# A change to a kernel

A Trainium2 kernel in raw Bass. Each change is traced through the code before it is run; then its result is given, and at the end why.

## The inputs

From the reference program:

~~~python
kernel_name = 'mk_adj_preln_d2_adj_r2_4ad4a1'
~~~

The reference program's inputs, by name, type and shape:

~~~text
x: float32 [16, 512, 384]
adj: float32 [16, 512, 512]
L0_gnn_Wl: float32 [2, 384, 384]
L0_gnn_bl: float32 [2, 384]
L0_gnn_Ws: float32 [2, 384, 384]
L0_gnn_bs: float32 [2, 384]
L0_gnn_Wr: float32 [2, 384, 384]
L0_gnn_br: float32 [2, 384]
L0_gnn_ln_w: float32 [2, 384]
L0_gnn_ln_b: float32 [2, 384]
L1_gnn_W_left: float32 [2, 384, 384]
L1_gnn_W_right: float32 [2, 384, 384]
L1_gnn_W_lin: float32 [2, 384, 384]
L1_gnn_b_lin: float32 [2, 384]
L1_gnn_ln_a: float32 [2, 384]
L1_gnn_ln_b: float32 [2, 384]
~~~

## The kernel

This version passes the check below. Parts that the changes do not touch are left out, as marked.

~~~python
from contextlib import ExitStack
import concourse.bass as bass
from concourse import mybir
ALU = mybir.AluOpType
ACT = mybir.ActivationFunctionType
AX_X = mybir.AxisListType.X
F32 = mybir.dt.float32
F32R = mybir.dt.float32r
P = 128
LAYERS = 4
NORM_EPS, ATT_EPS, SOFT_EPS, EXP_EPS = 1e-5, 1e-10, 1e-12, 1e-3
MIN_COLS = 256
def sections(last):
    out = []
    for l in range(LAYERS):
        out += [("E", 0, l)] + [("R", 1, 1)] * (l == 2) + [("F", 0, l)] + [("X", 1, 0)] * (l == 0)
        out += [("H", 0, l), ("T", 1, l), ("K", 0, l), ("E", 1, l)]
        out += [("R", 0, l)] * (l % 2) + [("F", 1, l)]
        ahead = l == LAYERS - 1
        out += [("X", 0, 0)] * (ahead and not last) + [("H", 1, l)]
        out += [("T", 0, (l + 1) % LAYERS)] * (not (ahead and last)) + [("K", 1, l)]
    return out + [("R", 1, 3)]
AHEAD = [("X", 0, 0), ("T", 0, 0)]
SOFT, EXPL, BOTH = (0, 1), (2, 3), (0, 1, 2, 3)
class Signal:
    def __init__(self, ctx, nc, name, keys, step=1, ahead=0):
        self.sem = ctx.enter_context(nc.semaphore(name))
        self.index = {k: n for n, k in enumerate(keys)}
        assert len(self.index) == len(keys)
        self.turn, self.step, self.ahead = len(keys), step, ahead
    def credit(self, eng):
        if self.turn > self.ahead:
            eng.sem_inc(self.sem, (self.turn - self.ahead) * self.step)
    def at(self, it, key, back=0):
        return (it + 1) * (self.turn * self.step) + (self.index[key] + 1 - back) * self.step
def program(nc, x, adj, adj_t, wl, bl, ws, bs, wr, br, ln_w, ln_b, w_left, w_right, w_lin, b_lin, ln_a, ln_b2, norm_t, out):
    G, S, D = x.shape
    NT, NC, PAIRS = S // P, D // P, G // 2
    DX = D + 2
    SCALE = float(D) ** -0.5
    LOOP, LAST = sections(False), sections(True)
    DIAG = NT
    def keys(section, layers, n, loop=LOOP):
        return [(b, l, i) for s, b, l in loop if s == section and l in layers for i in range(n)]
    def jobs_of(s, b, l):
        soft = l in SOFT
        if s == "T":
            return [("T", b, l, c) for c in range(NC)]
        if s == "E" and soft:
            return [("U", b, l, t) for t in range(NT)]
        if s == "E":
            return [("M", b, l, i) for i in range(2 * NC)]
        if s == "F" and soft:
            return [("V", b, l, i) for i in range(2 * NT)]
        if s == "F":
            return [("V", b, l, 0), ("V", b, l, 1)] + [(k, b, l, t) for t in range(NT) for k in ("UL", "UR")]
        if s == "H" and soft:
            return [("HS", b, l, t) for t in range(NT)]
        if s == "H":
            return [("V", b, l, 2), ("V", b, l, 3)]
        if s == "K":
            return [("D", b, l, i) for i in range(NT + 1) if soft] + [("C", b, l, t) for t in range(NT)]
        return []
    jobs = [j for s in LOOP for j in jobs_of(*s)]
    bank_of = {j: n % 8 for n, j in enumerate(jobs)}
    def occupants(order):
        held, before = {}, {}
        for turn in (0, 1):
            for j in [j for s in (LOOP if turn == 0 else order) for j in jobs_of(*s)]:
                before[j] = held.get(bank_of[j])
                held[bank_of[j]] = (j, turn)
        return {j: (k[0], 1 - k[1]) for j, k in before.items() if k}
    V_KEYS = [(b, l, i) for k, b, l, i in jobs if k == "V"]
    with ExitStack() as ctx:
        def sb(name, shape, dt=F32):
            return ctx.enter_context(nc.sbuf_tensor(name, shape, dt))
        def signal(name, k, step=1, ahead=0):
            return Signal(ctx, nc, name, k, step, ahead)
        bank = [ctx.enter_context(nc.psum_tensor(f"bank{i}", [P, 512], F32)) for i in range(8)]
        xs = [sb(f"x{b}", [P, NT, D]) for b in range(2)]
        adjs = [sb(f"adj{b}", [P, NT, S]) for b in range(2)]
        adjt = [sb(f"adjT{b}", [P, NT, S]) for b in range(2)]
        hthi = [sb(f"hThi{b}", [P, NC, S], F32R) for b in range(2)]
        htlo = [sb(f"hTlo{b}", [P, NC, S], F32R) for b in range(2)]
        HRING = 2
# ... lines 86 to 90 left out
        athi = sb("attThi", [P, NT + 1, S], F32R)
        atlo = sb("attTlo", [P, NT + 1, S], F32R)
# ... lines 93 to 99 left out
        RING = 2
# ... lines 101 to 105 left out
        gb = sb("gb", [P, 2, D])
# ... lines 107 to 124 left out
        gb_in = signal("gb_in", [1, 3], 32)
        gbt_in = ctx.enter_context(nc.semaphore("gbT_in"))
        stored = [signal(f"stored{b}", ["o"], 16) for b in range(2)]
        full = {k: signal("full_" + k, [(b, l, i) for kk, b, l, i in jobs if kk == k], 1, NC * (k == "T"))
                for k in ("T", "U", "M", "V", "HS", "D", "C", "UL", "UR")}
        masks_done = ctx.enter_context(nc.semaphore("masks_done"))
        mask_step = ctx.enter_context(nc.semaphore("mask_step"))
        const_done = ctx.enter_context(nc.semaphore("const_done"))
        relu_done = signal("relu_done", keys("T", BOTH, NC), 1, NC)
# ... lines 134 to 137 left out
        exp_done = signal("exp_done", keys("F", BOTH, NT))
# ... lines 139 to 143 left out
        rec_done = signal("rec_done", keys("F", SOFT, 1))
        rec2_done = signal("rec2_done", keys("F", SOFT, 1))
        biased_done = signal("biased_done", V_KEYS)
        vhi_done = signal("vhi_done", V_KEYS)
        vlo_done = signal("vlo_done", V_KEYS)
        hs_done = signal("hs_done", keys("H", SOFT, NT))
        dhi_done = signal("dhi_done", keys("K", SOFT, NT + 1))
        dlo_done = signal("dlo_done", keys("K", SOFT, NT + 1))
        mhi_done = signal("mhi_done", keys("E", EXPL, 2 * NC))
        mlo_done = signal("mlo_done", keys("E", EXPL, 2 * NC))
        adjr_done = signal("adjR_done", keys("F", (2,), 1))
        adjl_done = signal("adjL_done", keys("F", EXPL, 1))
        adjl2_done = signal("adjL2_done", keys("F", EXPL, 1))
        right_done = signal("right_done", keys("F", EXPL, NT))
        left_done = signal("left_done", keys("F", EXPL, NT))
        scores_done = signal("scores_done", keys("F", EXPL, NT))
        weighted_done = signal("weighted_done", keys("F", EXPL, NT))
        ahi_done = signal("ahi_done", keys("F", EXPL, NT))
        alo_done = signal("alo_done", keys("F", EXPL, NT))
        rsum_done = signal("rsum_done", keys("K", EXPL, NT))
        rrec_done = signal("rrec_done", keys("K", EXPL, NT))
        ctx_done = signal("ctx_done", keys("K", SOFT, NT))
        ectx_done = signal("ectx_done", keys("K", EXPL, NT))
# ... lines 167 to 170 left out
        root_done = signal("root_done", keys("K", BOTH, 1))
# ... lines 172 to 174 left out
        norm_done = signal("norm_done", keys("K", BOTH, NT))
        gain_done = signal("gain_done", keys("R", BOTH, NT))
        affine_done = signal("affine_done", keys("R", BOTH, NT))
        resid_done = signal("resid_done", keys("R", BOTH, NT))
# ... lines 179 to 183 left out
        xroot_done = signal("xroot_done", x_one, 1, 1)
# ... lines 185 to 187 left out
        wlo_done = [signal(f"wlo_done{s}", [1, 2, 3, 0], 1, 1) for s in range(3)]
        empties = {"T": relu_done, "U": exp_done, "M": mlo_done, "V": biased_done, "HS": hs_done,
                   "D": dlo_done, "UL": left_done, "UR": right_done}
        def w_turn(it, l):
            return it - (l == 0)
        def h_turn(it, b, l):
            return it - ((b, l) == (0, 0))
        def turns(eng, run, own):
            for s in own:
                s.credit(eng)
            for s in AHEAD:
                run(*s, -1, None)
            with eng.Fori(0, PAIRS - 1) as it:
                for s in LOOP:
                    run(*s, it, False)
            for s in LAST:
                run(*s, PAIRS - 1, True)
        block = ctx.enter_context(nc.Block())
        @block.sync
        def _(sp):
            w_dram = lambda s, l: ((wl, wr, ws) if l < 2 else (w_left, w_right, w_lin))[s][l % 2].rearrange("(c p) o -> p c o", p=P)
            b_dram = lambda s, l: ((bl, br, bs) if l < 2 else (None, None, b_lin))[s][l % 2:l % 2 + 1, :].partition_broadcast(P)
            def load_w(s, l, it):
                sp.dma_start(wraw[:, s], w_dram(s, l)).then_inc(w_in[s].sem, 16)
            def load_bias(s, l):
                sp.dma_start(bias[:, s, :], b_dram(s, l)).then_inc(bias_in[s].sem, 16)
            def load_x(b, pair):
                sp.dma_start(xs[b][:, :, :], x[pair * 2 + b].rearrange("(t p) d -> p t d", p=P)).then_inc(x_in[b].sem, 16)
            def load_adj(b, pair):
                sp.dma_start(adjs[b][:, :, :], adj[pair * 2 + b].rearrange("(t p) s -> p t s", p=P)).then_inc(adj_in[b].sem, 16)
            def load_adjt(b, pair):
                sp.dma_start(adjt[b][:, :, :], adj_t[pair * 2 + b].rearrange("(t p) s -> p t s", p=P)).then_inc(adjt_in[b].sem, 16)
# ... lines 220 to 231 left out
            def run(s, b, l, it, last):
                nxt = (l + 1) % LAYERS
                if s == "E" and b == 0 and l in (0, 2):
                    prev = it - (l == 0)
                    sp.wait_ge(affine_done.sem, affine_done.at(prev, (1, 3 if l == 0 else 1, NT - 1)))
                    g_, b_ = (ln_w, ln_b) if l == 0 else (ln_a, ln_b2)
                    sp.dma_start(gb[:, 0, :], g_[1:2, :].partition_broadcast(P)).then_inc(gb_in.sem, 16)
                    sp.dma_start(gb[:, 1, :], b_[1:2, :].partition_broadcast(P)).then_inc(gb_in.sem, 16)
                if s == "F" and b == 0:
                    for w in range(3):
                        sp.wait_ge(whi_done[w].sem, whi_done[w].at(w_turn(it, l), l))
                        sp.wait_ge(wlo_done[w].sem, wlo_done[w].at(w_turn(it, l), l))
                        load_w(w, nxt, it)
                if s == "H" and b == 1:
                    if l in SOFT:
                        sp.wait_ge(hs_done.sem, hs_done.at(it, (1, l, NT - 1)))
                    else:
                        sp.wait_ge(biased_done.sem, biased_done.at(it, (1, l, NT - 1)))
                    for w in range(3):
                        if w == 2 or nxt in SOFT:
                            load_bias(w, nxt)
                if s == "H" and l == LAYERS - 1 and not last:
                    sp.wait_ge(right_done.sem, right_done.at(it, (b, l, NT - 1)))
                    load_adj(b, it + 1)
                    sp.wait_ge(left_done.sem, left_done.at(it, (b, l, NT - 1)))
                    sp.wait_ge(weighted_done.sem, weighted_done.at(it, (b, l, NT - 1)))
                    load_adjt(b, it + 1)
                if s == "R" and l == LAYERS - 1:
                    sp.wait_ge(resid_done.sem, resid_done.at(it, (b, l, NT - 1)))
                    sp.dma_start(out[it * 2 + b].rearrange("(t p) d -> p t d", p=P), xs[b][:, :, :]).then_inc(stored[b].sem, 16)
                    sp.wait_ge(stored[b].sem, stored[b].at(it, "o"))
                    if not last:
                        load_x(b, it + 1)
            with sp.Fori(0, PAIRS - 1) as it:
                for s in LOOP:
                    run(*s, it, False)
            for s in LAST:
                run(*s, PAIRS - 1, True)
        @block.tensor
        def _(pe):
            before = {False: occupants(LOOP), True: occupants(LAST)}
            def open_bank(job, it, last):
                if last is not None:
                    (k, b, l, i), turn = before[last][job]
                    s = empties[k] if k != "C" else ctx_done if l in SOFT else ectx_done
                    if not (k == "M" and job[0] in ("UL", "UR")):
                        pe.wait_ge(s.sem, s.at(it - turn, (b, l, i)))
                return bank[bank_of[job]]
            def split_product(dst, terms):
                total = 3 * len(terms)
                k = 0
                for shi, slo, rhi, rlo in terms:
                    for a, c in ((shi, rhi), (shi, rlo), (slo, rhi)):
                        ins = pe.matmul(dst, a, c, start=(k == 0), stop=(k == total - 1))
                        k += 1
                return ins
            def wait_h(b, l, it):
                pe.wait_ge(hthi_done.sem, hthi_done.at(h_turn(it, b, l), (b, l, NC - 1)))
                pe.wait_ge(htlo_done.sem, htlo_done.at(h_turn(it, b, l), (b, l, NC - 1)))
            def wait_w(s, l, it):
                pe.wait_ge(whi_done[s].sem, whi_done[s].at(w_turn(it, l), l))
                pe.wait_ge(wlo_done[s].sem, wlo_done[s].at(w_turn(it, l), l))
            def rows_times_w(job, b, t, s, it, last):
                dst = open_bank(job, it, last)
                cols = slice(t * P, (t + 1) * P)
                split_product(dst[:, 0:D], [(hthi[b][:, c, cols], htlo[b][:, c, cols], whi[:, s, c, :], wlo[:, s, c, :])
                                            for c in range(NC)]).then_inc(full[job[0]].sem, 1)
# ... lines 299 to 310 left out
                        ins.then_inc(full["T"].sem, 1)
# ... lines 312 to 327 left out
                                                  for c in range(NC)]).then_inc(full["M"].sem, 1)
# ... lines 329 to 358 left out
                        ins.then_inc(full["D"].sem, 1)
# ... lines 360 to 369 left out
                                                    for a, v in pairs]).then_inc(full["C"].sem, 1)
# ... lines 371 to 379 left out
                                                     for j in range(NT)]).then_inc(full["C"].sem, 1)
# ... lines 381 to 383 left out
        def source_of(kind, b, l, i):
            return bank[bank_of[(kind, b, l, i)]]
        @block.scalar
        def _(act):
            def split_w(s, l, it):
                act.wait_ge(w_in[s].sem, w_in[s].at(it, l))
                act.activation(whi[:, s], wraw[:, s], ACT.Copy).then_inc(whi_done[s].sem, 1)
            def value_hi(b, l, i, it):
                dst = vhi[:, i, :] if l in SOFT else linhi[:, i, 0:D]
                act.wait_ge(biased_done.sem, biased_done.at(it, (b, l, i)))
                act.activation(dst, biased[:, biased_done.index[(b, l, i)] % RING, :], ACT.Copy).then_inc(vhi_done.sem, 1)
            def att_hi(b, l, t, it):
                act.wait_ge(weighted_done.sem, weighted_done.at(it, (b, l, t)))
                act.activation(athi[:, t, :], e[:, t, :], ACT.Copy).then_inc(ahi_done.sem, 1)
            def run(s, b, l, it, last):
                soft = l in SOFT
                if s == "X" or (s, l) == ("R", 1):
                    ph = 0 if s == "X" else 1
                    act.wait_ge(xoff_done.sem, xoff_done.at(it, (b, ph)))
                    if s == "X":
                        pt = (0, 0) if b == 1 else (1, 3)
                        if last is not None:
                            act.wait_ge(relu_done.sem, relu_done.at(h_turn(it, *pt), (*pt, NC - 1)))
                            act.wait_ge(resid_done.sem, resid_done.at(it - b, (b, 3, NT - 1)))
                    for t in range(NT):
                        act.activation(n[:, t, :], xs[b][:, t, :], ACT.Identity, bias=xvec["off"][:, b, ph, t:t + 1],
                                       scale=xvec["root"][:, b, ph, t:t + 1]).then_inc(xnorm_done.sem, 1)
                if s == "T":
                    for c in range(NC):
                        act.wait_ge(full["T"].sem, full["T"].at(it, (b, l, c)))
                        act.wait_ge(hthi_done.sem, hthi_done.at(it, (b, l, c), HRING))
                        act.wait_ge(htlo_done.sem, htlo_done.at(it, (b, l, c), HRING))
                        if l % 2:
                            g = l // 2
                            act.activation(htf[:, relu_done.index[(b, l, c)] % HRING, :], source_of("T", b, l, c)[:, :], ACT.Relu, bias=gbt[:, g, 1, c:c + 1],
                                           scale=gbt[:, g, 0, c:c + 1]).then_inc(relu_done.sem, 1)
                        else:
                            act.activation(htf[:, relu_done.index[(b, l, c)] % HRING, :], source_of("T", b, l, c)[:, :], ACT.Relu).then_inc(relu_done.sem, 1)
                if s == "E" and not soft:
                    for i in range(2 * NC):
                        act.wait_ge(full["M"].sem, full["M"].at(it, (b, l, i)))
                        act.activation(mhi[:, i, :], source_of("M", b, l, i)[:, :], ACT.Copy).then_inc(mhi_done.sem, 1)
                if s == "E" and soft:
                    for t in range(NT):
                        act.wait_ge(nmax_done.sem, nmax_done.at(it, (b, l, t)))
                        if t == 0:
                            act.wait_ge(diag_done.sem, diag_done.at(it, (b, l, 0), 1))
                            act.wait_ge(alo_done.sem, alo_done.at(it - 1, (1, 3, NT - 1)))
                        act.activation(e[:, t, :], source_of("U", b, l, t)[:, :], ACT.Exp, bias=vecs["nmax"][:, b, l, t:t + 1],
                                       scale=SCALE, accum_out=vecs["esum"][:, b, l, t:t + 1]).then_inc(exp_done.sem, 1)
                if s == "F" and soft:
                    for i in range(2 * NT):
                        value_hi(b, l, i, it)
                if s == "F" and not soft:
                    value_hi(b, l, 0, it)
                    value_hi(b, l, 1, it)
                    for t in range(NT):
                        act.wait_ge(scores_done.sem, scores_done.at(it, (b, l, t)))
                        act.activation(e[:, t, :], e[:, t, :], ACT.Exp, scale=SCALE).then_inc(exp_done.sem, 1)
                        if t > 0:
                            att_hi(b, l, t - 1, it)
                if s == "H" and b == 1:
                    k, i = ("V", 2 * NT - 1) if soft else ("M", 2 * NC - 1)
                    act.wait_ge(full[k].sem, full[k].at(it, (b, l, i)))
                    split_w(0, (l + 1) % LAYERS, it)
                    split_w(1, (l + 1) % LAYERS, it)
                if s == "H" and not soft:
                    att_hi(b, l, NT - 1, it)
                    value_hi(b, l, 2, it)
                    value_hi(b, l, 3, it)
                if s == "K":
                    if b == 1:
                        k, i = ("HS", NT - 1) if soft else ("V", NT - 1)
                        act.wait_ge(full[k].sem, full[k].at(it, (b, l, i)))
                        split_w(2, (l + 1) % LAYERS, it)
                    if soft:
                        for i in range(NT + 1):
                            act.wait_ge(full["D"].sem, full["D"].at(it, (b, l, i)))
                            act.activation(athi[:, i, :], source_of("D", b, l, i)[:, :], ACT.Copy).then_inc(dhi_done.sem, 1)
                    else:
                        for t in range(NT):
                            act.wait_ge(rrec_done.sem, rrec_done.at(it, (b, l, t)))
                            act.activation(n[:, t, :], source_of("C", b, l, t)[:, 0:D], ACT.Copy,
                                           scale=vecs["rec"][:, b, l, t:t + 1]).then_inc(ectx_done.sem, 1)
                    act.wait_ge(off_done.sem, off_done.at(it, (b, l, 0)))
                    for t in range(NT):
                        act.activation(n[:, t, :], n[:, t, :], ACT.Identity, bias=vecs["off"][:, b, l, t:t + 1],
                                       scale=vecs["rs"][:, b, l, t:t + 1]).then_inc(norm_done.sem, 1)
            for s in range(3):
                split_w(s, 0, -1)
# ... lines 474 to 476 left out
        def _(dve):
            def add_bias(b, l, i, it):
                slot = i // NT if l in SOFT else 2
                dve.wait_ge(full["V"].sem, full["V"].at(it, (b, l, i)))
                if i % NT == 0:
                    dve.wait_ge(bias_in[slot].sem, bias_in[slot].at(w_turn(it, l), l))
                dve.wait_ge(vhi_done.sem, vhi_done.at(it, (b, l, i), RING))
                dve.wait_ge(vlo_done.sem, vlo_done.at(it, (b, l, i), RING))
                dve.tensor_tensor(biased[:, biased_done.index[(b, l, i)] % RING, :], source_of("V", b, l, i)[:, 0:D],
                                  bias[:, slot, :], ALU.add).then_inc(biased_done.sem, 1)
            def att_lo(b, l, t, it):
                dve.wait_ge(ahi_done.sem, ahi_done.at(it, (b, l, t)))
                dve.tensor_tensor(atlo[:, t, :], e[:, t, :], athi[:, t, :].bitcast(F32), ALU.subtract).then_inc(alo_done.sem, 1)
            def norm_x(b, ph, it):
                for t in range(NT):
                    dve.bn_stats(stats[:, t, :], xs[b][:, t, :]).then_inc(xstats_done.sem, 1)
                dve.wait_ge(xstats_done.sem, xstats_done.at(it, (b, ph, NT - 1)))
                dve.tensor_copy(carrier[:, :], stats[:, NT - 1, 0:1])
                for t in range(NT):
                    dve.bn_aggr(xmv[:, b, ph, t, :], stats[:, t, :]).then_inc(xaggr_done.sem, 1)
                dve.wait_ge(xaggr_done.sem, xaggr_done.at(it, (b, ph, NT - 1)))
                dve.tensor_scalar(xvec["va"][:, b, ph, :], xmv[:, b, ph, :, 1], NORM_EPS, None, ALU.add).then_inc(xva_done.sem, 1)
                dve.wait_ge(xroot_done.sem, xroot_done.at(it, (b, ph)))
                dve.scalar_tensor_tensor(out=xvec["off"][:, b, ph, :], in0=xmv[:, b, ph, :, 0], scalar=-1.0,
                                         in1=xvec["root"][:, b, ph, :], op0=ALU.mult, op1=ALU.mult).then_inc(xoff_done.sem, 1)
            def run(s, b, l, it, last):
                soft = l in SOFT
# ... lines 504 to 520 left out
                        dve.tensor_tensor(mlo[:, i, :], source_of("M", b, l, i)[:, :], mhi[:, i, :].bitcast(F32),
                                          ALU.subtract).then_inc(mlo_done.sem, 1)
                if s == "F" and soft:
                    if l == 0:
                        dve.wait_ge(adj_in[b].sem, adj_in[b].at(it - 1, "a"))
                    for i in range(2 * NT):
# ... lines 527 to 531 left out
                        else:
# ... lines 533 to 535 left out
                            dve.tensor_tensor_reduce(diag_scratch[:, :], e[:, t, t * P:(t + 1) * P], ident[:, :], 1.0, 0.0,
                                                     ALU.mult, ALU.add, v["diag"][:, t:t + 1]).then_inc(diag_done.sem, 1)
                    dve.scalar_tensor_tensor(out=v["den"], in0=v["esum"], scalar=ATT_EPS, in1=v["dsum"],
                                             op0=ALU.mult, op1=ALU.add).then_inc(den_done.sem, 1)
                    dve.wait_ge(den_done.sem, den_done.at(it, (b, l, 0)))
                    dve.reciprocal(v["rec"], v["den"]).then_inc(rec_done.sem, 1)
                    dve.wait_ge(rec_done.sem, rec_done.at(it, (b, l, 0)))
                    dve.tensor_tensor(v["rec2"], v["rec"], v["rec"], ALU.mult).then_inc(rec2_done.sem, 1)
                if s == "F" and not soft:
                    add_bias(b, l, 0, it)
                    add_bias(b, l, 1, it)
                    if l == 2:
                        dve.wait_ge(adjr_done.sem, adjr_done.at(it, (b, l, 0)))
                    dve.wait_ge(adjl2_done.sem, adjl2_done.at(it, (b, l, 0)))
                    for t in range(NT):
                        lo = t * P
                        dve.wait_ge(full["UL"].sem, full["UL"].at(it, (b, l, t)))
                        if t == 0:
                            dve.wait_ge(ahi_done.sem, ahi_done.at(it, (b, l, 0), 1))
                        if t > 0:
                            dve.tensor_tensor(e[:, t, 0:lo], source_of("UL", b, l, t)[:, 0:lo], adjt[b][:, t, 0:lo], ALU.mult)
                        dve.tensor_tensor(lower[:, t, :], source_of("UL", b, l, t)[:, lo:lo + P], upper[:, t, :],
                                          ALU.mult).then_inc(left_done.sem, 1)
                        dve.wait_ge(full["UR"].sem, full["UR"].at(it, (b, l, t)))
                        dve.tensor_tensor(e[:, t, lo:S], source_of("UR", b, l, t)[:, lo:S], adjs[b][:, t, lo:S],
                                          ALU.mult).then_inc(right_done.sem, 1)
                        if t >= 2:
                            att_lo(b, l, t - 2, it)
                if s == "H" and soft:
                    dve.wait_ge(bias_in[2].sem, bias_in[2].at(w_turn(it, l), l))
                    for t in range(NT):
                        dve.wait_ge(full["HS"].sem, full["HS"].at(it, (b, l, t)))
                        dve.tensor_tensor(hs[:, t, :], source_of("HS", b, l, t)[:, 0:D], bias[:, 2, :], ALU.add).then_inc(hs_done.sem, 1)
                if s == "H" and not soft:
                    att_lo(b, l, NT - 2, it)
                    add_bias(b, l, 2, it)
                    att_lo(b, l, NT - 1, it)
                    add_bias(b, l, 3, it)
                if s == "K":
                    if soft:
                        for i in range(NT + 1):
                            dve.wait_ge(dhi_done.sem, dhi_done.at(it, (b, l, i)))
                            dve.tensor_tensor(atlo[:, i, :], source_of("D", b, l, i)[:, :], athi[:, i, :].bitcast(F32),
                                              ALU.subtract).then_inc(dlo_done.sem, 1)
                        dve.wait_ge(hs_done.sem, hs_done.at(it, (b, l, NT - 1)))
                        dve.wait_ge(diag_done.sem, diag_done.at(it, (b, l, NT - 1)))
                    for t in range(NT):
                        dve.wait_ge(full["C"].sem, full["C"].at(it, (b, l, t)))
                        if soft:
                            dve.scalar_tensor_tensor(out=n[:, t, :], in0=hs[:, t, :], scalar=v["diag"][:, t:t + 1],
                                                     in1=source_of("C", b, l, t)[:, 0:D], op0=ALU.mult, op1=ALU.add).then_inc(ctx_done.sem, 1)
                            dve.wait_ge(ctx_done.sem, ctx_done.at(it, (b, l, t)))
                        else:
                            dve.tensor_scalar(v["den"][:, t:t + 1], source_of("C", b, l, t)[:, D:D + 1], ATT_EPS, None,
                                              ALU.add).then_inc(rsum_done.sem, 1)
                            dve.wait_ge(rsum_done.sem, rsum_done.at(it, (b, l, t)))
                            dve.reciprocal(v["rec"][:, t:t + 1], v["den"][:, t:t + 1]).then_inc(rrec_done.sem, 1)
                            dve.wait_ge(ectx_done.sem, ectx_done.at(it, (b, l, t)))
                        dve.bn_stats(stats[:, t, :], n[:, t, :]).then_inc(stats_done.sem, 1)
# ... lines 595 to 600 left out
                    if soft:
                        dve.tensor_tensor(v["va"], var, v["rec2"], ALU.mult).then_inc(va_done.sem, 1)
                        dve.wait_ge(va_done.sem, va_done.at(it, (b, l, 0)))
                        dve.tensor_scalar(v["vb"], v["va"], SOFT_EPS, None, ALU.add).then_inc(vb_done.sem, 1)
                        dve.wait_ge(root_done.sem, root_done.at(it, (b, l, 0)))
                        dve.tensor_tensor(v["rs"], v["root"], v["rec"], ALU.mult).then_inc(rs_done.sem, 1)
                    else:
                        dve.tensor_scalar(v["va"], var, float(D) / (D - 1), None, ALU.mult).then_inc(va_done.sem, 1)
                        dve.wait_ge(root_done.sem, root_done.at(it, (b, l, 0)))
                        dve.tensor_scalar(v["vb"], v["root"], EXP_EPS, None, ALU.add).then_inc(eps_done.sem, 1)
                        dve.wait_ge(eps_done.sem, eps_done.at(it, (b, l, 0)))
                        dve.reciprocal(v["rs"], v["vb"]).then_inc(rs_done.sem, 1)
                    dve.wait_ge(rs_done.sem, rs_done.at(it, (b, l, 0)))
                    dve.scalar_tensor_tensor(out=v["off"], in0=mean, scalar=-1.0, in1=v["rs"],
                                             op0=ALU.mult, op1=ALU.mult).then_inc(off_done.sem, 1)
                if s == "R":
                    for t in range(NT):
                        dve.wait_ge(affine_done.sem, affine_done.at(it, (b, l, t)))
                        dve.scalar_tensor_tensor(out=xs[b][:, t, :], in0=n[:, t, :], scalar=0.0, in1=xs[b][:, t, :],
                                                 op0=ALU.max, op1=ALU.add).then_inc(resid_done.sem, 1)
                    if l == 1:
                        dve.wait_ge(resid_done.sem, resid_done.at(it, (b, l, NT - 1)))
                        norm_x(b, 1, it)
            dve.memset(half[:, 0, :], 0.5).then_inc(const_done, 1)
            dve.memset(half[:, 1, :], -0.5).then_inc(const_done, 1)
            dve.memset(linhi[:, :, D:DX].bitcast(F32), 1.0).then_inc(const_done, 1)
            dve.memset(linlo[:, :, D:DX].bitcast(F32), 0.0).then_inc(const_done, 1)
            dve.wait_ge(masks_done, 3)
            turns(dve, run, [hthi_done, max_done, nmax_done, masked_done, diag_done, den_done, rec_done, rec2_done, biased_done,
                             hs_done, dlo_done, mlo_done, right_done, left_done, alo_done, rsum_done, rrec_done, ctx_done,
                             stats_done, aggr_done, va_done, vb_done, eps_done, rs_done, off_done, resid_done,
                             xstats_done, xaggr_done, xva_done, xoff_done])
        @block.gpsimd
        def _(pool):
            def split_w(s, l, it):
                pool.wait_ge(whi_done[s].sem, whi_done[s].at(it, l))
                pool.tensor_tensor(wlo[:, s], wraw[:, s], whi[:, s].bitcast(F32), ALU.subtract).then_inc(wlo_done[s].sem, 1)
            def value_lo(b, l, i, it):
                hi, dst = (vhi[:, i, :], vlo[:, i, :]) if l in SOFT else (linhi[:, i, 0:D], linlo[:, i, 0:D])
                pool.wait_ge(vhi_done.sem, vhi_done.at(it, (b, l, i)))
                pool.tensor_tensor(dst, biased[:, biased_done.index[(b, l, i)] % RING, :], hi.bitcast(F32),
                                   ALU.subtract).then_inc(vlo_done.sem, 1)
            def diagonal(a):
                v = a[:, :, :].rearrange("p t s -> p (t s)")
                return [v[:, t * (S + P):t * (S + P) + P] for t in range(NT)]
            def weigh(b, l, t, it):
                pool.wait_ge(exp_done.sem, exp_done.at(it, (b, l, t)))
                pool.tensor_tensor(e[:, t, :], e[:, t, :], adjt[b][:, t, :], ALU.mult).then_inc(weighted_done.sem, 1)
            def run(s, b, l, it, last):
                soft = l in SOFT
                if s == "T":
                    for c in range(NC):
                        pool.wait_ge(hthi_done.sem, hthi_done.at(it, (b, l, c)))
                        pool.tensor_tensor(htlo[b][:, c, :], htf[:, relu_done.index[(b, l, c)] % HRING, :], hthi[b][:, c, :].bitcast(F32),
                                           ALU.subtract).then_inc(htlo_done.sem, 1)
                if s == "F" and soft:
                    for i in range(NT):
# ... lines 658 to 665 left out
                if s == "F" and not soft:
                    if l == 2:
# ... lines 668 to 671 left out
                        pool.wait_ge(adjt_in[b].sem, adjt_in[b].at(it - 1, "a"))
                    pool.wait_ge(left_done.sem, left_done.at(it, (b, l, 0), 1))
                    if l == 2 and b == 0:
                        pool.wait_ge(full["D"].sem, full["D"].at(it, (1, 1, NT)))
                    for t, blk in enumerate(diagonal(adjt[b])):
                        ins = pool.tensor_tensor(upper[:, t, :], blk, m_up[:, :], ALU.mult)
                    ins.then_inc(adjl_done.sem, 1)
                    pool.wait_ge(adjl_done.sem, adjl_done.at(it, (b, l, 0)))
                    for t, blk in enumerate(diagonal(adjt[b])):
                        ins = pool.tensor_tensor(upper[:, t, :], blk, upper[:, t, :], ALU.subtract)
                    ins.then_inc(adjl2_done.sem, 1)
                    value_lo(b, l, 0, it)
                    value_lo(b, l, 1, it)
                    for t in range(NT):
                        blk = diagonal(e)[t]
                        pool.wait_ge(right_done.sem, right_done.at(it, (b, l, t)))
                        pool.tensor_tensor(blk, blk, lower[:, t, :], ALU.add).then_inc(scores_done.sem, 1)
                        if t > 0:
                            weigh(b, l, t - 1, it)
                if s == "H" and b == 1:
                    split_w(0, (l + 1) % LAYERS, it)
                    split_w(1, (l + 1) % LAYERS, it)
                if s == "H" and not soft:
                    weigh(b, l, NT - 1, it)
                    value_lo(b, l, 2, it)
                    value_lo(b, l, 3, it)
                if s == "K":
                    if b == 1:
                        split_w(2, (l + 1) % LAYERS, it)
                    src = vb_done if soft else va_done
                    pool.wait_ge(src.sem, src.at(it, (b, l, 0)))
                    pool.tensor_tensor(vecs["root"][:, b, l, :], vecs["vb" if soft else "va"][:, b, l, :],
                                       half[:, 1 if soft else 0, :], ALU.pow).then_inc(root_done.sem, 1)
                if s == "R":
                    pool.wait_ge(gb_in.sem, gb_in.at(it, l))
                    for t in range(NT):
                        pool.wait_ge(norm_done.sem, norm_done.at(it, (b, l, t)))
                        pool.tensor_tensor(n[:, t, :], n[:, t, :], gb[:, 0, :], ALU.mult).then_inc(gain_done.sem, 1)
                        pool.wait_ge(gain_done.sem, gain_done.at(it, (b, l, t)))
                        pool.tensor_tensor(n[:, t, :], n[:, t, :], gb[:, 1, :], ALU.add).then_inc(affine_done.sem, 1)
                if s == "X" or (s, l) == ("R", 1):
                    ph = 0 if s == "X" else 1
                    pool.wait_ge(xva_done.sem, xva_done.at(it, (b, ph)))
                    pool.tensor_tensor(xvec["root"][:, b, ph, :], xvec["va"][:, b, ph, :], half[:, 1, :],
                                       ALU.pow).then_inc(xroot_done.sem, 1)
            for m in (ident, m_up, m_lo):
                pool.memset(m[:, :], 1.0).then_inc(mask_step, 1)
# ... lines 719 to 721 left out
                                   pattern=[[sign, P]], channel_multiplier=-sign).then_inc(masks_done, 1)
            pool.wait_ge(masks_done, 3)
            pool.wait_ge(const_done, 4)
            for s in range(3):
                split_w(s, 0, -1)
            turns(pool, run, [htlo_done, upper_done, lower_done, vlo_done, adjr_done, adjl_done, adjl2_done, scores_done,
                              weighted_done, root_done, gain_done, affine_done, xroot_done, *wlo_done])
_NAMES = ["L0_gnn_Wl", "L0_gnn_bl", "L0_gnn_Ws", "L0_gnn_bs", "L0_gnn_Wr", "L0_gnn_br", "L0_gnn_ln_w", "L0_gnn_ln_b",
          "L1_gnn_W_left", "L1_gnn_W_right", "L1_gnn_W_lin", "L1_gnn_b_lin", "L1_gnn_ln_a", "L1_gnn_ln_b"]
def kernel(**inputs):
    import numpy as _np
    import concourse.bacc as _bacc
    from concourse import mybir as _mybir
    from concourse.bass_utils import run_bass_kernel_spmd as _run
    nc = _bacc.Bacc("TRN2", target_bir_lowering=False, num_devices=1)
    arrays, args = {}, []
    def give(name, a):
        a = _np.ascontiguousarray(a)
        arrays[f"in_{name}_dram"] = a
        args.append(nc.dram_tensor(f"in_{name}_dram", a.shape, _mybir.dt.from_np(a.dtype), kind="ExternalInput").ap())
    x = _np.asarray(inputs["x"])
    adj = _np.asarray(inputs["adj"])
    give("x", x)
    give("adj", adj)
    give("adj_t", adj.transpose(0, 2, 1))
    for name in _NAMES:
        a = _np.asarray(inputs[name])
        give(name, a.transpose(0, 2, 1) if a.ndim == 3 else a)
    norms = _np.stack([_np.asarray(inputs[k])[0] for k in ("L0_gnn_ln_w", "L0_gnn_ln_b", "L1_gnn_ln_a", "L1_gnn_ln_b")])
    give("norm_t", norms.reshape(2, 2, -1, P).transpose(3, 0, 1, 2))
    out = nc.dram_tensor("out_0_dram", x.shape, _mybir.dt.float32, kind="ExternalOutput").ap()
    program(nc, *args, out)
    r = _run(nc, [arrays], core_ids=[0])
    return r.results[0]["out_0_dram"]
~~~

## The check

Each version is built for the chip and then run in the instruction-level simulator with its race detector on. The run must end, and the outputs must be finite and agree with the reference within bounds. A version can fail by a data race, a semaphore race, a deadlock, NaN or inf, wrong values, a read of memory that it has not written, or a refusal by the build. The simulator fills memory that was never written with NaN and refuses most reads of bytes that still belong to an earlier tile.

## Change 1, to the kernel above

~~~diff
--- before.py
+++ after.py
@@ -14,10 +14,10 @@
     out = []
     for l in range(LAYERS):
         out += [("E", 0, l)] + [("R", 1, 1)] * (l == 2) + [("F", 0, l)] + [("X", 1, 0)] * (l == 0)
-        out += [("H", 0, l), ("T", 1, l), ("K", 0, l), ("E", 1, l)]
-        out += [("R", 0, l)] * (l % 2) + [("F", 1, l)]
+        out += [("H", 0, l), ("D", 0, l), ("T", 1, l), ("K", 0, l), ("E", 1, l)]
         ahead = l == LAYERS - 1
-        out += [("X", 0, 0)] * (ahead and not last) + [("H", 1, l)]
+        out += [("R", 0, l)] * (l % 2) + [("X", 0, 0)] * (ahead and not last)
+        out += [("F", 1, l), ("H", 1, l), ("D", 1, l)]
         out += [("T", 0, (l + 1) % LAYERS)] * (not (ahead and last)) + [("K", 1, l)]
     return out + [("R", 1, 3)]
 AHEAD = [("X", 0, 0), ("T", 0, 0)]
@@ -53,13 +53,15 @@
         if s == "F" and soft:
             return [("V", b, l, i) for i in range(2 * NT)]
         if s == "F":
-            return [("V", b, l, 0), ("V", b, l, 1)] + [(k, b, l, t) for t in range(NT) for k in ("UL", "UR")]
+            return [("V", b, l, 0)] + [(k, b, l, t) for t in range(NT) for k in ("UL", "UR")]
         if s == "H" and soft:
             return [("HS", b, l, t) for t in range(NT)]
         if s == "H":
-            return [("V", b, l, 2), ("V", b, l, 3)]
+            return [("V", b, l, t) for t in range(1, NT)]
+        if s == "D":
+            return [("D", b, l, i) for i in range(NT + 1) if soft]
         if s == "K":
-            return [("D", b, l, i) for i in range(NT + 1) if soft] + [("C", b, l, t) for t in range(NT)]
+            return [("C", b, l, t) for t in range(NT)]
         return []
     jobs = [j for s in LOOP for j in jobs_of(*s)]
     bank_of = {j: n % 8 for n, j in enumerate(jobs)}
@@ -147,8 +149,8 @@
         vhi_done = signal("vhi_done", V_KEYS)
         vlo_done = signal("vlo_done", V_KEYS)
         hs_done = signal("hs_done", keys("H", SOFT, NT))
-        dhi_done = signal("dhi_done", keys("K", SOFT, NT + 1))
-        dlo_done = signal("dlo_done", keys("K", SOFT, NT + 1))
+        dhi_done = signal("dhi_done", keys("D", SOFT, NT + 1))
+        dlo_done = signal("dlo_done", keys("D", SOFT, NT + 1))
         mhi_done = signal("mhi_done", keys("E", EXPL, 2 * NC))
         mlo_done = signal("mlo_done", keys("E", EXPL, 2 * NC))
         adjr_done = signal("adjR_done", keys("F", (2,), 1))
@@ -250,16 +252,14 @@
                     for w in range(3):
                         if w == 2 or nxt in SOFT:
                             load_bias(w, nxt)
-                if s == "H" and l == LAYERS - 1 and not last:
+                if s == "D" and l == LAYERS - 1 and not last:
                     sp.wait_ge(right_done.sem, right_done.at(it, (b, l, NT - 1)))
                     load_adj(b, it + 1)
-                    sp.wait_ge(left_done.sem, left_done.at(it, (b, l, NT - 1)))
                     sp.wait_ge(weighted_done.sem, weighted_done.at(it, (b, l, NT - 1)))
                     load_adjt(b, it + 1)
                 if s == "R" and l == LAYERS - 1:
                     sp.wait_ge(resid_done.sem, resid_done.at(it, (b, l, NT - 1)))
-                    sp.dma_start(out[it * 2 + b].rearrange("(t p) d -> p t d", p=P), xs[b][:, :, :]).then_inc(stored[b].sem, 16)
-                    sp.wait_ge(stored[b].sem, stored[b].at(it, "o"))
+                    sp.dma_start(out[it * 2 + b].rearrange("(t p) d -> p t d", p=P), n[:, :, :]).then_inc(stored[b].sem, 16)
                     if not last:
                         load_x(b, it + 1)
             with sp.Fori(0, PAIRS - 1) as it:
@@ -267,6 +267,8 @@
                     run(*s, it, False)
             for s in LAST:
                 run(*s, PAIRS - 1, True)
+            for b in range(2):
+                sp.wait_ge(stored[b].sem, stored[b].at(PAIRS - 1, "o"))
         @block.tensor
         def _(pe):
             before = {False: occupants(LOOP), True: occupants(LAST)}
@@ -401,10 +403,10 @@
                     ph = 0 if s == "X" else 1
                     act.wait_ge(xoff_done.sem, xoff_done.at(it, (b, ph)))
                     if s == "X":
-                        pt = (0, 0) if b == 1 else (1, 3)
+                        if last is not None and b == 1:
+                            act.wait_ge(relu_done.sem, relu_done.at(it - 1, (0, 0, NC - 1)))
                         if last is not None:
-                            act.wait_ge(relu_done.sem, relu_done.at(h_turn(it, *pt), (*pt, NC - 1)))
-                            act.wait_ge(resid_done.sem, resid_done.at(it - b, (b, 3, NT - 1)))
+                            act.wait_ge(stored[b].sem, stored[b].at(it - b, "o"))
                     for t in range(NT):
                         act.activation(n[:, t, :], xs[b][:, t, :], ACT.Identity, bias=xvec["off"][:, b, ph, t:t + 1],
                                        scale=xvec["root"][:, b, ph, t:t + 1]).then_inc(xnorm_done.sem, 1)
@@ -436,31 +438,26 @@
                         value_hi(b, l, i, it)
                 if s == "F" and not soft:
                     value_hi(b, l, 0, it)
-                    value_hi(b, l, 1, it)
                     for t in range(NT):
                         act.wait_ge(scores_done.sem, scores_done.at(it, (b, l, t)))
                         act.activation(e[:, t, :], e[:, t, :], ACT.Exp, scale=SCALE).then_inc(exp_done.sem, 1)
                         if t > 0:
                             att_hi(b, l, t - 1, it)
-                if s == "H" and b == 1:
-                    k, i = ("V", 2 * NT - 1) if soft else ("M", 2 * NC - 1)
-                    act.wait_ge(full[k].sem, full[k].at(it, (b, l, i)))
-                    split_w(0, (l + 1) % LAYERS, it)
-                    split_w(1, (l + 1) % LAYERS, it)
                 if s == "H" and not soft:
                     att_hi(b, l, NT - 1, it)
-                    value_hi(b, l, 2, it)
-                    value_hi(b, l, 3, it)
+                    for t in range(1, NT):
+                        value_hi(b, l, t, it)
+                if s == "D" and soft:
+                    for i in range(NT + 1):
+                        act.wait_ge(full["D"].sem, full["D"].at(it, (b, l, i)))
+                        act.activation(athi[:, i, :], source_of("D", b, l, i)[:, :], ACT.Copy).then_inc(dhi_done.sem, 1)
                 if s == "K":
                     if b == 1:
                         k, i = ("HS", NT - 1) if soft else ("V", NT - 1)
                         act.wait_ge(full[k].sem, full[k].at(it, (b, l, i)))
-                        split_w(2, (l + 1) % LAYERS, it)
-                    if soft:
-                        for i in range(NT + 1):
-                            act.wait_ge(full["D"].sem, full["D"].at(it, (b, l, i)))
-                            act.activation(athi[:, i, :], source_of("D", b, l, i)[:, :], ACT.Copy).then_inc(dhi_done.sem, 1)
-                    else:
+                        for w in range(3):
+                            split_w(w, (l + 1) % LAYERS, it)
+                    if not soft:
                         for t in range(NT):
                             act.wait_ge(rrec_done.sem, rrec_done.at(it, (b, l, t)))
                             act.activation(n[:, t, :], source_of("C", b, l, t)[:, 0:D], ACT.Copy,
@@ -487,6 +484,9 @@
             def att_lo(b, l, t, it):
                 dve.wait_ge(ahi_done.sem, ahi_done.at(it, (b, l, t)))
                 dve.tensor_tensor(atlo[:, t, :], e[:, t, :], athi[:, t, :].bitcast(F32), ALU.subtract).then_inc(alo_done.sem, 1)
+            def weigh(b, l, t, it):
+                dve.wait_ge(exp_done.sem, exp_done.at(it, (b, l, t)))
+                dve.tensor_tensor(e[:, t, :], e[:, t, :], adjt[b][:, t, :], ALU.mult).then_inc(weighted_done.sem, 1)
             def norm_x(b, ph, it):
                 for t in range(NT):
                     dve.bn_stats(stats[:, t, :], xs[b][:, t, :]).then_inc(xstats_done.sem, 1)
@@ -543,7 +543,6 @@
                     dve.tensor_tensor(v["rec2"], v["rec"], v["rec"], ALU.mult).then_inc(rec2_done.sem, 1)
                 if s == "F" and not soft:
                     add_bias(b, l, 0, it)
-                    add_bias(b, l, 1, it)
                     if l == 2:
                         dve.wait_ge(adjr_done.sem, adjr_done.at(it, (b, l, 0)))
                     dve.wait_ge(adjl2_done.sem, adjl2_done.at(it, (b, l, 0)))
@@ -559,6 +558,8 @@
                         dve.wait_ge(full["UR"].sem, full["UR"].at(it, (b, l, t)))
                         dve.tensor_tensor(e[:, t, lo:S], source_of("UR", b, l, t)[:, lo:S], adjs[b][:, t, lo:S],
                                           ALU.mult).then_inc(right_done.sem, 1)
+                        if t >= 1:
+                            weigh(b, l, t - 1, it)
                         if t >= 2:
                             att_lo(b, l, t - 2, it)
                 if s == "H" and soft:
@@ -568,15 +569,18 @@
                         dve.tensor_tensor(hs[:, t, :], source_of("HS", b, l, t)[:, 0:D], bias[:, 2, :], ALU.add).then_inc(hs_done.sem, 1)
                 if s == "H" and not soft:
                     att_lo(b, l, NT - 2, it)
+                    weigh(b, l, NT - 1, it)
+                    add_bias(b, l, 1, it)
+                    att_lo(b, l, NT - 1, it)
                     add_bias(b, l, 2, it)
-                    att_lo(b, l, NT - 1, it)
                     add_bias(b, l, 3, it)
+                if s == "D" and soft:
+                    for i in range(NT + 1):
+                        dve.wait_ge(dhi_done.sem, dhi_done.at(it, (b, l, i)))
+                        dve.tensor_tensor(atlo[:, i, :], source_of("D", b, l, i)[:, :], athi[:, i, :].bitcast(F32),
+                                          ALU.subtract).then_inc(dlo_done.sem, 1)
                 if s == "K":
                     if soft:
-                        for i in range(NT + 1):
-                            dve.wait_ge(dhi_done.sem, dhi_done.at(it, (b, l, i)))
-                            dve.tensor_tensor(atlo[:, i, :], source_of("D", b, l, i)[:, :], athi[:, i, :].bitcast(F32),
-                                              ALU.subtract).then_inc(dlo_done.sem, 1)
                         dve.wait_ge(hs_done.sem, hs_done.at(it, (b, l, NT - 1)))
                         dve.wait_ge(diag_done.sem, diag_done.at(it, (b, l, NT - 1)))
                     for t in range(NT):
@@ -614,9 +618,14 @@
                     dve.scalar_tensor_tensor(out=v["off"], in0=mean, scalar=-1.0, in1=v["rs"],
                                              op0=ALU.mult, op1=ALU.mult).then_inc(off_done.sem, 1)
                 if s == "R":
+                    dve.wait_ge(gb_in.sem, gb_in.at(it, l))
+                    for t in range(NT):
+                        dve.wait_ge(norm_done.sem, norm_done.at(it, (b, l, t)))
+                        dve.tensor_tensor(n[:, t, :], n[:, t, :], gb[:, 0, :], ALU.mult).then_inc(gain_done.sem, 1)
                     for t in range(NT):
                         dve.wait_ge(affine_done.sem, affine_done.at(it, (b, l, t)))
-                        dve.scalar_tensor_tensor(out=xs[b][:, t, :], in0=n[:, t, :], scalar=0.0, in1=xs[b][:, t, :],
+                        dst = xs[b] if l == 1 else n
+                        dve.scalar_tensor_tensor(out=dst[:, t, :], in0=n[:, t, :], scalar=0.0, in1=xs[b][:, t, :],
                                                  op0=ALU.max, op1=ALU.add).then_inc(resid_done.sem, 1)
                     if l == 1:
                         dve.wait_ge(resid_done.sem, resid_done.at(it, (b, l, NT - 1)))
@@ -627,7 +636,7 @@
             dve.memset(linlo[:, :, D:DX].bitcast(F32), 0.0).then_inc(const_done, 1)
             dve.wait_ge(masks_done, 3)
             turns(dve, run, [hthi_done, max_done, nmax_done, masked_done, diag_done, den_done, rec_done, rec2_done, biased_done,
-                             hs_done, dlo_done, mlo_done, right_done, left_done, alo_done, rsum_done, rrec_done, ctx_done,
+                             hs_done, dlo_done, mlo_done, right_done, left_done, weighted_done, gain_done, alo_done, rsum_done, rrec_done, ctx_done,
                              stats_done, aggr_done, va_done, vb_done, eps_done, rs_done, off_done, resid_done,
                              xstats_done, xaggr_done, xva_done, xoff_done])
         @block.gpsimd
@@ -643,9 +652,6 @@
             def diagonal(a):
                 v = a[:, :, :].rearrange("p t s -> p (t s)")
                 return [v[:, t * (S + P):t * (S + P) + P] for t in range(NT)]
-            def weigh(b, l, t, it):
-                pool.wait_ge(exp_done.sem, exp_done.at(it, (b, l, t)))
-                pool.tensor_tensor(e[:, t, :], e[:, t, :], adjt[b][:, t, :], ALU.mult).then_inc(weighted_done.sem, 1)
             def run(s, b, l, it, last):
                 soft = l in SOFT
                 if s == "T":
@@ -681,32 +687,26 @@
                         ins = pool.tensor_tensor(upper[:, t, :], blk, upper[:, t, :], ALU.subtract)
                     ins.then_inc(adjl2_done.sem, 1)
                     value_lo(b, l, 0, it)
-                    value_lo(b, l, 1, it)
                     for t in range(NT):
                         blk = diagonal(e)[t]
                         pool.wait_ge(right_done.sem, right_done.at(it, (b, l, t)))
                         pool.tensor_tensor(blk, blk, lower[:, t, :], ALU.add).then_inc(scores_done.sem, 1)
-                        if t > 0:
-                            weigh(b, l, t - 1, it)
-                if s == "H" and b == 1:
-                    split_w(0, (l + 1) % LAYERS, it)
-                    split_w(1, (l + 1) % LAYERS, it)
                 if s == "H" and not soft:
-                    weigh(b, l, NT - 1, it)
-                    value_lo(b, l, 2, it)
-                    value_lo(b, l, 3, it)
+                    for t in range(1, NT):
+                        value_lo(b, l, t, it)
                 if s == "K":
                     if b == 1:
-                        split_w(2, (l + 1) % LAYERS, it)
+                        split_w(0, (l + 1) % LAYERS, it)
+                        split_w(1, (l + 1) % LAYERS, it)
                     src = vb_done if soft else va_done
                     pool.wait_ge(src.sem, src.at(it, (b, l, 0)))
                     pool.tensor_tensor(vecs["root"][:, b, l, :], vecs["vb" if soft else "va"][:, b, l, :],
                                        half[:, 1 if soft else 0, :], ALU.pow).then_inc(root_done.sem, 1)
+                    if b == 1:
+                        split_w(2, (l + 1) % LAYERS, it)
                 if s == "R":
                     pool.wait_ge(gb_in.sem, gb_in.at(it, l))
                     for t in range(NT):
-                        pool.wait_ge(norm_done.sem, norm_done.at(it, (b, l, t)))
-                        pool.tensor_tensor(n[:, t, :], n[:, t, :], gb[:, 0, :], ALU.mult).then_inc(gain_done.sem, 1)
                         pool.wait_ge(gain_done.sem, gain_done.at(it, (b, l, t)))
                         pool.tensor_tensor(n[:, t, :], n[:, t, :], gb[:, 1, :], ALU.add).then_inc(affine_done.sem, 1)
                 if s == "X" or (s, l) == ("R", 1):
@@ -725,7 +725,7 @@
             for s in range(3):
                 split_w(s, 0, -1)
             turns(pool, run, [htlo_done, upper_done, lower_done, vlo_done, adjr_done, adjl_done, adjl2_done, scores_done,
-                              weighted_done, root_done, gain_done, affine_done, xroot_done, *wlo_done])
+                              root_done, affine_done, xroot_done, *wlo_done])
 _NAMES = ["L0_gnn_Wl", "L0_gnn_bl", "L0_gnn_Ws", "L0_gnn_bs", "L0_gnn_Wr", "L0_gnn_br", "L0_gnn_ln_w", "L0_gnn_ln_b",
           "L1_gnn_W_left", "L1_gnn_W_right", "L1_gnn_W_lin", "L1_gnn_b_lin", "L1_gnn_ln_a", "L1_gnn_ln_b"]
 def kernel(**inputs):
~~~

### Trace

1. The diff in order.
- `sections`: a new section ("D", b, l) follows H. X(0,0) moves from after F(1,3) to right after R(0,3).
- `jobs_of`: explicit F has only V 0, explicit H has V 1 to NT-1, and D jobs leave K. All bank numbers `n % 8` are renumbered.
- `dhi_done` and `dlo_done` are keyed by "D".
- sync: the adj reloads move to section D, and the `left_done` wait goes. The output store reads `n` instead of `xs[b]`. The `stored` wait after it goes, and two are added at the program's end.
- scalar: X waits on `stored` in place of `resid_done`. The weight splits all go into K(1). Value and D work is re-ordered.
- vector: takes over `weigh` and the gain multiply. `resid` writes `n` when l is 3.
- gpsimd: loses `weigh` and the gain multiply, and splits weights in K.
- The credit of `weighted_done` and `gain_done` goes from gpsimd to vector.

2. Keys and banks. Explicit V keys were 0,1 | 2,3 and are now 0 | 1,2,3. `add_bias(b, l, 0..3)` and `value_hi` walk the same order, so the slots `index % RING` agree. Every D key used in `run` of section D exists. The tensor engine's loop over jobs is left out and unchanged, so whether it takes its order from `jobs_of` cannot be read. Nothing is concluded from it.

3. Does `weigh` on the vector engine deadlock? At trip t=1 the vector engine issues right(1), then `weigh(..., 0)`, which waits for exp(0). That needs scores(0) from gpsimd, which needs right(0), issued a trip earlier. At t=2, `weigh` 1 precedes `att_lo` 0, whose `ahi_done` 0 follows weighted 0. At the end, H has `att_lo` NT-2, `weigh` NT-1, bias 1, `att_lo` NT-1. Scalar H runs `att_hi` NT-1 and then values 1 to 3. Each wait points to earlier work, and the chain advances.

4. Removed `left_done` wait before `load_adjt`. The readers of `adjt` are the off-diagonal multiply, gpsimd's `diagonal(adjt[b])` and `weigh`. The vector engine waits `adjl2_done` before its loop, and left work precedes `weigh` NT-1. `dve.wait_ge(exp_done.sem, ...)` also passes only after scores, hence after `right_done` of the same t, which is issued behind the left reads. `weighted_done` at NT-1 covers them.

5. Gain on the vector engine. `dve.wait_ge(gb_in.sem, gb_in.at(it, l))` and the `norm_done` waits come along. Gpsimd waits `gain_done` per t before adding, and the residual waits `affine_done` per t. The sync reload of `gb` waits for the last affine, which follows the last gain. Credits: `weighted_done` and `gain_done` each leave the gpsimd list and enter the vector list once.

6. Weight splits. In K(1) the scalar engine waits `full["HS"]` or `full["V"]` at its last index before writing `whi`. Tensor matmuls finish in program order, as the Trainium skill's TensorE page states, so the earlier reads are done. Gpsimd follows through `whi_done`, and its root comes before `split_w(2)`. Sync's next `load_w` in F(0) waits for `whi_done` and `wlo_done`. No cycle appears.

7. The store and `stored`. `stored` has one key and step 16, so `at(-1)` is 16 and `at(0)` is 32. The credit is in lines left out, but the passing code's wait for `at(0)` = 32 after one store needs a credit of 16. X(1,0) in trip 0 asks 16 and passes. X(0,0) in trip `it` asks `at(it)`, which is the store just issued by R(0,3). `load_x` after the store no longer conflicts, since the store reads `n` and `resid_done` ends the reads of `xs[b]`.

8. Who overwrites `n` after the store of R(0,3) has been issued? `n` carries no batch index: it is `n[:, t, :]` for both batches, and the store reads `n[:, :, :]`.
- In a LOOP trip the order is R(0,3), X(0,0), F(1,3), H(1,3), D(1,3), T(0,0), K(1,3). Scalar X contains `act.wait_ge(stored[b].sem, stored[b].at(it - b, "o"))` with b=0. The later K(1,3) write of `n` is on the same scalar engine behind that wait, so the loop is ordered.
- In LAST, `[("X", 0, 0)] * (ahead and not last)` is empty, and T(0,0) is absent too. The order is R(0,3), F(1,3), H(1,3), D(1,3), K(1,3).

9. Following LAST, where `it` is PAIRS-1. Sync at R(0,3) waits `resid_done` (0,3,NT-1), issues the DMA `out <- n[:, :, :]`, and does not wait. `load_x` is skipped since `last` is true. Sync then runs H(1,3), waits `biased_done` and loads biases, then goes on to R(1,3).

Scalar in K(1,3) waits `full["V"]`, splits weights, waits `rrec_done` (1,3,0) and runs `act.activation(n[:, t, :], source_of("C", b, l, t)[:, 0:D], ACT.Copy, ...)`. `rrec_done` comes from the vector reciprocal behind `full["C"]`. None of these depends on `stored[0]`.

The only printed waits on `stored` are the scalar one inside X and the sync ones at the program's very end. X(1,0) of LAST comes earlier and asks for `stored[1]` of the preceding pair.

10. Could another edge supply the order? The store's completion is shown by its semaphore, `stored[0]`. The Trainium skill's DMA page says that only the full increment means the data has landed, and that placing DMAs on the same queue does not order them. In LAST no engine waits for the bias loads of H(1,3), so they prove nothing about the store. `resid_done` orders the start of the store, not its end. The old program stored from `xs[0]`, which K(1,3) does not write, and waited in sync, so no left-out line needed such a guard for `n`. The store's read of `n` and the scalar write in K(1,3) are therefore unordered in LAST.

11. Is the second store safe? R(1,3) writes `n` and waits through to `resid_done` (1,3). In the loop the next write of `n` is X(1,0), guarded by `stored[1].at(it - 1)`. In LAST nothing follows. That store is ordered, and the closing waits cover both outputs.

12. Other removed X waits. X(0,0) dropped `relu_done` (1,3): T(1,3) precedes K(0,3) and R(0,3), and scalar itself waited `full["T"]` there. X(1,0) keeps `relu_done` (0,0) at it-1. The residual wait is implied by `stored`, whose store began after `resid_done`.

13. Weighing. The unordered pair in LAST exists on every run: the DMA read of `n` for batch 0 against the scalar write of `n` in K(1,3). In time the store may well finish first, with F and H between them, so values may be right; a detector of missing order still reports it. The left-out tensor loop is the remaining uncertainty, with a deadlock as its lesser possibility. The forecast is a data race on `n` in the last pair.

Verdict before the run: it fails with a data race (chance of passing: 12 in 100).

### Result

The version failed with a data race.

~~~text
RaceCondition: Single-core race (core 0)
WRITE(n) without proper synchronization with prior op READ(n) that updates stored0 to 144, but this WRITE only waited on stored0 >= 128. The prior op is SDMA packets on HWDGE queue of SP (qSPDynamicHW) engines 0,1,2,3,4,5,6,7,8,9,10,11,12,13,14,15 (#258 on engine 0).
Prior Instruction I-264 :  SP DMACopy wait:S[resid_done]>=140 out=[dt.float32@out_0_dram_set+2752512:[[384, 128], [49152, 4], [1, 384]]] in=[dt.float32@n_set:[[1536, 128], [384, 4], [1, 384]]] queue=qSPDynamicHW mode=Copy oob_is_err=True cce_op=AluOpType.bypass single_packet=False ant_dge_precooked=True  update:S[stored0]+=16
Current Instruction I-6209 : ACT Activation wait:S[rrec_done]>=141 out=[dt.float32@n_set:[[1536, 128], [1, 384]]] in=[dt.float32@bank0_set:[[512, 128], [1, 384]], 0, dt.float32@rec_set+28:[[32, 128], [1, 1]], 0] func=ActivationFunctionType.Copy  update:S[ectx_done]++1
~~~

## Trying a fix

Steps 8 to 10 found this fault. I-264 is the store of R(0,3) at it 7, raising stored0 to 144; I-6209 is K(1,3) at t 0. Its 128 comes from X(0,0) at it 6. Scalar needs the missing wait before that first write, in LAST only.

~~~diff
--- before.py
+++ after.py
@@ -459,4 +459,6 @@
                             split_w(w, (l + 1) % LAYERS, it)
                     if not soft:
+                        if last and (b, l) == (1, LAYERS - 1):
+                            act.wait_ge(stored[0].sem, stored[0].at(it, "o"))
                         for t in range(NT):
                             act.wait_ge(rrec_done.sem, rrec_done.at(it, (b, l, t)))
~~~

The wait asks for 144, the count after the last store of batch 0, before K(1,3) writes n. Later writes by vector and gpsimd follow through norm_done. The store depends only on resid_done of R(0,3), so no cycle forms. The run had already passed the loop; what remains is K(1,3), R(1,3), the closing waits and the comparison of values, where a hidden second fault is unlikely. Chance of passing: 92 in 100.

The patched version passed the check.

The run confirms that scalar's wait closes the race and that no second fault shows in the simulator; the patched version was not run on a chip. It cures the fault: the store still reads `n`, and only the overlap of that store with scalar's K(1,3) writes in `LAST` is given up. The forecast's "depends only on `resid_done`" is false: sync's waits in E(0,2) and F(0,3), among others, stand before the store, all for work ahead of K(1,3).

## Why change 1 failed

The rule that decides the case, from the Trainium skill's page on DMA, is that only the full semaphore increment shows a transfer has finished. A writer of the store's source is ordered once it has waited for that count, or is ordered after a wait for it.

Before the change the store read `xs[b]`, which K does not write, and sync waited for `stored` before any reload.

A chip has the same missing order, so it could store overwritten rows; likely seldom, since F and H lie between (not run).

The trace in hindsight. Steps 8 to 10 decided it, and they hold.

Step 1 is false in "All bank numbers `n % 8` are renumbered". Where l is soft, U, V, HS and C stay on their banks, because the count ahead of each is unchanged; the D jobs change place with the T jobs listed beside them, T(0,2) after D(1,1) included. Where l is explicit, V 1 moves behind the eight UL and UR jobs, so they shift by one bank while V 1 keeps its own, and V 0, V 2, V 3, M, C and the T jobs listed there stay.

Step 2 left the tensor loop open, as its lines are left out; the patched version's pass settles in the simulator that it neither deadlocks nor races. Step 7's credit of 16 is confirmed by 144 and 128.

To carry over. When a store reads a buffer that is written again and the wait for the store stands in a section of its own, check every sequence, the peeled last trip included, for a next writer that is not ordered after such a wait.
